# A change to a kernel

A Trainium2 kernel in Tile for eight cores. Each change is traced through the code before it is run; then its result is given, and at the end why.

## The inputs

From the reference program:

~~~python
kernel_name = 'mk_audio_tower_d1_tok_aud1d512_r4_2ed2b3'
~~~

The reference program's inputs, by name, type and shape, before any split over the cores:

~~~text
x: bfloat16 [64, 5000]
L0_tok_weight: bfloat16 [16, 5000, 128]
L0_tok_bias: bfloat16 [16, 128]
L0_tok_mask: bfloat16 [5000, 128]
L0_attn_W_dq: bfloat16 [128, 64]
L0_attn_W_uq: bfloat16 [64, 128]
L0_attn_W_qr: bfloat16 [64, 16]
L0_attn_W_dkv: bfloat16 [128, 85]
L0_attn_W_ukv: bfloat16 [85, 256]
L0_attn_W_kr: bfloat16 [128, 16]
L0_attn_W_o: bfloat16 [128, 128]
L0_attn_q_ln_g: bfloat16 [64]
L0_attn_q_ln_b: bfloat16 [64]
L0_attn_kv_ln_g: bfloat16 [85]
L0_attn_kv_ln_b: bfloat16 [85]
L0_ffn_gate_w: bfloat16 [64, 128]
L0_ffn_w1: bfloat16 [64, 128, 64]
L0_ffn_w3: bfloat16 [64, 128, 64]
L0_ffn_w2: bfloat16 [64, 64, 128]
L0_ffn_sw1: bfloat16 [128, 128]
L0_ffn_sw3: bfloat16 [128, 128]
L0_ffn_sw2: bfloat16 [128, 128]
~~~

## The kernel

This version passes the check below.

~~~python
import ml_dtypes
import numpy as np
from concourse import mybir, bass
A = ("core_a", "core_b", "hbm")
BF = mybir.dt.bfloat16
F32 = mybir.dt.float32
I32 = mybir.dt.int32
OP = mybir.AluOpType
ACT = mybir.ActivationFunctionType
AX = mybir.AxisListType
NEG = -1e30
SC = 1.0 / np.sqrt(18.0)
def input_shard_spec():
    return {
        "x": (None, A),
        "L0_tok_weight": (None, A, None),
        "L0_tok_mask": (A, None),
    }
def _tables():
    t = np.arange(128)
    pos = t % 16
    q = t[:, None] % 32
    k = np.arange(32)[None, :]
    allowed = (q // 16 == k // 16) & (k <= q)
    mb = np.where(allowed, 0.0, NEG).astype(np.float32)
    ut = (t[:, None] < t[None, :]).astype(np.float32)
    sel = np.zeros((128, 128), np.float32)
    for e in range(16):
        sel[e] = (pos == e)
    bt = np.concatenate([mb, mb, ut, sel], 1)
    qt = np.ones((128, 128), np.float32)
    for p in range(128):
        c = p % 32
        if c in (16, 17):
            qt[p] = np.cos(pos)
        elif c in (18, 19):
            qt[p] = np.sin(pos)
    ft = np.concatenate([qt, np.cos(pos)[:, None], np.sin(pos)[:, None]], 1)
    place = np.zeros((32, 384), np.float32)
    for h in range(8):
        for c in range(2):
            place[2 * h + c, 32 * h + 16 + c] = 1.0
            place[16 + 2 * h + c, 32 * h + 18 + c] = 1.0
    low = np.zeros((8, 8 * 128), np.float32)
    for r in range(8):
        low[:r, r * 128:(r + 1) * 128] = 1.0
    b = ml_dtypes.bfloat16
    return bt.astype(b), ft.astype(np.float32), place.astype(b), low.astype(b)
def kernel(tc, ins, outs):
    nc = tc.nc
    out = outs[0]
    W = ins["L0_tok_weight"]
    bt_np, ft_np, place_np, low_np = _tables()
    bt_d = nc.inline_tensor(bt_np)
    ft_d = nc.inline_tensor(ft_np)
    place_d = nc.inline_tensor(place_np)
    low_d = nc.inline_tensor(low_np)
    pid = nc.sync.partition_id()
    ET = mybir.EngineType
    CH = [2, 2, 2, 2, 2, 2, 2, 1, 1]
    with tc.sbuf_pool(name="sb", bufs=1) as sb, \
         tc.psum_pool(name="psh", bufs=1) as psh, \
         tc.psum_pool(name="psm", bufs=2) as psm, \
         tc.manual_schedule(engines={ET.PE, ET.Activation, ET.DVE, ET.SP}):
        def T(shape, dt, name):
            return sb.tile(shape, dt, name=name)
        def misc(dt=F32):
            t = psm.tile([128, 512], F32, name="m")
            return t[:] if dt == F32 else t[:].bitcast(BF)
        dummy = psh.tile([128, 512], F32, name="dummy")
        h_ps = psh.tile([128, 512], F32, name="h")
        h = h_ps[:, 0:128]
        zt = T([128, 128], BF, "zt")
        nc.vector.memset(zt[:], 0.0)
        def warm(n, cols=128):
            r = zt[:] if cols == 128 else zt[:].unsqueeze(1).broadcast_to([128, cols // 128, 128])
            for _ in range(n):
                nc.tensor.matmul(dummy[:, 0:cols], lhsT=zt[:], rhs=r, start=True, stop=True, skip_group_check=True)
        ident = T([128, 128], BF, "ident")
        nc.gpsimd.memset(ident[:], 1.0)
        nc.gpsimd.affine_select(ident[:], ident[:], pattern=[[-1, 128]], compare_op=OP.is_equal,
                                fill=0.0, base=0, channel_multiplier=1)
        ident = ident[:]
        xs = T([64, 625], BF, "xs")
        mk = T([125, 640], BF, "mk")
        nc.sync.dma_start(out=xs[:], in_=ins["x"][:, :])
        nc.scalar.dma_start(out=mk[:], in_=ins["L0_tok_mask"].rearrange("(p j) d -> p (j d)", p=125))
        nc.scalar.preload_act_table_set("natural_log_exp_and_others")
        wt = []
        e0 = 0
        for c, n in enumerate(CH):
            w = T([125, n, 640], BF, "w%d" % c)
            nc.sync.dma_start(out=w[:], in_=W[e0:e0 + n].rearrange("e (p j) d -> p e (j d)", p=125))
            wt.append(w)
            e0 += n
        wraw = T([128, 213], BF, "wraw")
        kr = T([128, 16], BF, "kr")
        ukv = T([85, 256], BF, "ukv")
        uq = T([64, 128], BF, "uq")
        qr = T([64, 16], BF, "qr")
        wo = T([128, 128], BF, "wo")
        gw = T([64, 128], BF, "gw")
        bias = T([16, 128], BF, "bias")
        gbq = T([64, 2], BF, "gbq")
        gbk = T([117, 2], BF, "gbk")
        sw1 = T([128, 128], BF, "sw1")
        sw3 = T([128, 128], BF, "sw3")
        sw2 = T([128, 128], BF, "sw2")
        bt = T([128, 320], BF, "bt")
        ft = T([128, 130], F32, "ft")
        wkr = T([117, 384], BF, "wkr")
        low = T([8, 128], BF, "low")
        nc.gpsimd.memset(gbk[:, 0:1], 1.0)
        nc.gpsimd.memset(gbk[:, 1:2], 0.0)
        pq = nc.gpsimd
        pq.dma_start(out=gbq[:, 0:1], in_=ins["L0_attn_q_ln_g"].rearrange("(p o) -> p o", o=1))
        pq.dma_start(out=gbq[:, 1:2], in_=ins["L0_attn_q_ln_b"].rearrange("(p o) -> p o", o=1))
        pq.dma_start(out=gbk[0:85, 0:1], in_=ins["L0_attn_kv_ln_g"].rearrange("(p o) -> p o", o=1))
        pq.dma_start(out=gbk[0:85, 1:2], in_=ins["L0_attn_kv_ln_b"].rearrange("(p o) -> p o", o=1))
        pq.dma_start(out=kr[:], in_=ins["L0_attn_W_kr"][:, :])
        pq.dma_start(out=qr[:], in_=ins["L0_attn_W_qr"][:, :])
        pq.dma_start(out=bias[:], in_=ins["L0_tok_bias"][:, :])
        pq.dma_start(out=wkr[85:117, :], in_=place_d[:, :])
        dq = nc.sync
        dq.dma_start(out=wraw[:, 0:64], in_=ins["L0_attn_W_dq"][:, :])
        dq.dma_start(out=wraw[:, 64:149], in_=ins["L0_attn_W_dkv"][:, :])
        dq.dma_start(out=ukv[:], in_=ins["L0_attn_W_ukv"][:, :])
        dq.dma_start(out=uq[:], in_=ins["L0_attn_W_uq"][:, :])
        dq.dma_start(out=bt[:], in_=bt_d[:, :])
        dq.dma_start(out=ft[:], in_=ft_d[:, :])
        dq.dma_start(out=wo[:], in_=ins["L0_attn_W_o"][:, :])
        dq.dma_start(out=gw[:], in_=ins["L0_ffn_gate_w"][:, :])
        mb2 = bt[:, 0:64]
        ut = bt[:, 64:192]
        sel = bt[0:16, 192:320]
        qtab = ft[:, 0:128]
        shift = T([128, 128], BF, "shift")
        nc.gpsimd.memset(shift[:], 1.0)
        nc.gpsimd.affine_select(shift[:], shift[:], pattern=[[-1, 128]], compare_op=OP.is_equal,
                                fill=0.0, base=1, channel_multiplier=1)
        zq = T([128, 65], BF, "zq")
        zk = T([128, 118], BF, "zk")
        vv = T([128, 8, 17], BF, "vv")
        G = T([128, 128], BF, "G")
        ones = T([128, 1], BF, "ones")
        eps = T([128, 1], F32, "eps")
        wqr = T([64, 8, 32], BF, "wqr")
        nc.gpsimd.memset(zq[:, 0:1], 1.0)
        nc.gpsimd.memset(zk[:, 0:1], 1.0)
        nc.gpsimd.memset(vv[:, :, 16:17], 1.0)
        nc.gpsimd.memset(G[:], 0.0)
        nc.gpsimd.memset(ones[:], 1.0)
        nc.gpsimd.memset(eps[:], 1e-5)
        nc.gpsimd.memset(wqr[:], 0.0)
        nc.gpsimd.memset(wkr[0:85, :], 0.0)
        cent = T([128, 128], BF, "cent")
        nc.vector.tensor_scalar(cent[:], ident, -1.0 / 128, None, op0=OP.add)
        warm(4, 512)
        xT = T([125, 5, 64], BF, "xT")
        xtp = misc(BF)
        for j in range(5):
            nc.tensor.transpose(xtp[0:125, 64 * j:64 * j + 64], xs[:, j:j + 621:5], ident[0:64, 0:64])
        nc.vector.tensor_copy(xT[:].rearrange("p a b -> p (a b)"), xtp[0:125, 0:320])
        warm(5, 512)
        mine = T([64, 16, 128], BF, "mine")
        aq = T([64, 65], BF, "aq")
        ak = T([117, 118], BF, "ak")
        gbf = T([117, 4], F32, "gbf")
        esel = T([128, 64, 32], BF, "esel")
        krp = kr[:].rearrange("p (h c) -> p h c", c=2)
        def pairs(lo):
            return wraw[:, lo:lo + 16].rearrange("p (h c) -> p h c", c=2)
        e0 = 0
        with tc.psum_pool(name="psw", bufs=4) as psw:
            for c, n in enumerate(CH):
                nc.vector.tensor_tensor(wt[c][:], wt[c][:], mk[:].unsqueeze(1).broadcast_to([125, n, 640]), op=OP.mult)
                acc = psw.tile([64, 512], F32, name="acc")
                for j in range(5):
                    nc.tensor.matmul(acc[:, 0:128 * n], lhsT=xT[:, j, :], rhs=wt[c][:, :, 128 * j:128 * j + 128],
                                     start=(j == 0), stop=(j == 4))
                nc.scalar.copy(mine[:, e0:e0 + n, :].rearrange("p a b -> p (a b)"), acc[:, 0:128 * n])
                e0 += n
                if c == 1:
                    nc.scalar.copy(esel[:, 0:32, :], ident[:, 0:32].unsqueeze(2).broadcast_to([128, 32, 32]))
                if c == 2:
                    nc.scalar.copy(esel[:, 32:64, :], ident[:, 32:64].unsqueeze(2).broadcast_to([128, 32, 32]))
                if c == 5:
                    nc.vector.tensor_copy(gbf[0:64, 0:2], gbq[:])
                    nc.vector.tensor_copy(gbf[:, 2:4], gbk[:])
                    nc.vector.tensor_scalar(aq[:], shift[0:64, 0:65], gbf[0:64, 0:1], None, op0=OP.mult)
                    nc.vector.tensor_copy(aq[:, 0:1], gbq[:, 1:2])
                    nc.vector.tensor_scalar(ak[:], shift[0:117, 0:118], gbf[:, 2:3], None, op0=OP.mult)
                    nc.vector.tensor_copy(ak[:, 0:1], gbk[:, 1:2])
                if c == 6:
                    nc.vector.tensor_copy(wraw[:, 149:165], kr[:])
                    nc.vector.tensor_copy(pairs(165)[:, :, 0:1], krp[:, :, 1:2])
                    nc.vector.tensor_scalar(pairs(165)[:, :, 1:2], krp[:, :, 0:1], -1.0, None, op0=OP.mult)
                    nc.vector.tensor_scalar(wraw[:, 181:197], wraw[:, 165:181], -1.0, None, op0=OP.mult)
                    nc.vector.tensor_copy(wraw[:, 197:213], kr[:])
        every = T([128, 8, 128], BF, "every")
        with tc.collective(replica_groups=[list(range(8))], shared_outs=[every[:]], sems=1) as cc:
            (recv,) = cc.sems
            inc = cc.remote_dma_broadcast_einops(every[:], mine[:].rearrange("p e d -> p (e d)"), remote_sem=recv,
                                                 rearrange="R (S b) (e p) -> S (b e) R p", sizes={"e": 16})
            cc.wait_inc(recv, inc, acquire=[every[:]])
        w1 = [T([128, 16, 64], BF, "w1_%d" % i) for i in range(4)]
        w3 = [T([128, 16, 64], BF, "w3_%d" % i) for i in range(4)]
        w2 = [T([128, 4, 256], BF, "w2_%d" % i) for i in range(4)]
        nc.gpsimd.tensor_copy(w1[0][0:1, 0, 0:1], mine[0:1, 15, 0:1])
        for i in range(4):
            nc.sync.dma_start(out=w1[i][:], in_=ins["L0_ffn_w1"][16 * i:16 * i + 16].rearrange("e d h -> d e h"))
            nc.sync.dma_start(out=w3[i][:], in_=ins["L0_ffn_w3"][16 * i:16 * i + 16].rearrange("e d h -> d e h"))
            nc.sync.dma_start(out=w2[i][:], in_=ins["L0_ffn_w2"][16 * i:16 * i + 16].rearrange(
                "e (h j) d -> (e h) (j d)", j=2).rearrange("(g p) f -> p g f", p=128))
            if i == 0:
                nc.sync.dma_start(out=sw1[:], in_=ins["L0_ffn_sw1"][:, :])
                nc.sync.dma_start(out=sw3[:], in_=ins["L0_ffn_sw3"][:, :])
                nc.sync.dma_start(out=sw2[:], in_=ins["L0_ffn_sw2"][:, :])
                nc.sync.dma_start(out=low[:], in_=low_d[:, bass.ds(pid * 128, 128)])
        nc.gpsimd.tensor_copy(wqr[:, :, 0:16], uq[:].rearrange("p (h c) -> p h c", c=16))
        qr3 = qr[:].rearrange("p (h c) -> p h c", c=2)
        nc.gpsimd.tensor_copy(wqr[:, :, 16:18], qr3)
        nc.gpsimd.tensor_copy(wqr[:, :, 18:20], qr3)
        nc.gpsimd.tensor_copy(wkr[0:85, 0:256].rearrange("p (h c) -> p h c", c=32)[:, :, 0:16],
                              ukv[:, 0:128].rearrange("p (h c) -> p h c", c=16))
        nc.gpsimd.tensor_copy(wkr[0:85, 256:384], ukv[:, 128:256])
        wpp = misc()
        nc.tensor.matmul(wpp[:, 0:213], lhsT=cent[:], rhs=wraw[:], start=True, stop=True)
        wp = T([128, 213], BF, "wp")
        rs = T([128, 2], F32, "rs")
        nc.vector.reduce_sum(rs[:, 0:1], wpp[:, 0:64], axis=AX.X)
        nc.vector.reduce_sum(rs[:, 1:2], wpp[:, 64:149], axis=AX.X)
        nc.vector.tensor_scalar(rs[:, 0:1], rs[:, 0:1], 1.0 / 64, None, op0=OP.mult)
        nc.vector.tensor_scalar(rs[:, 1:2], rs[:, 1:2], 1.0 / 85, None, op0=OP.mult)
        nc.scalar.copy(wp[:, 149:213], wpp[:, 149:213])
        nc.vector.tensor_scalar(wp[:, 0:64], wpp[:, 0:64], rs[:, 0:1], None, op0=OP.subtract)
        nc.vector.tensor_scalar(wp[:, 64:149], wpp[:, 64:149], rs[:, 1:2], None, op0=OP.subtract)
        wqp = misc()
        nc.tensor.matmul(wqp[0:65, 0:256], lhsT=aq[:], rhs=wqr[:].rearrange("p h c -> p (h c)"), start=True, stop=True)
        wq = T([65, 256], BF, "wq")
        nc.scalar.activation(wq[:], wqp[0:65, 0:256], ACT.Copy, scale=float(SC))
        wkp = misc()
        nc.tensor.matmul(wkp[0:118, 0:384], lhsT=ak[:], rhs=wkr[:], start=True, stop=True)
        wk = T([118, 384], BF, "wk")
        nc.scalar.copy(wk[:], wkp[0:118, 0:384])
        warm(8)
        htp = misc()
        nc.tensor.matmul(htp[:, 0:128], lhsT=bias[:], rhs=sel, start=True, stop=False)
        for r in range(8):
            nc.tensor.matmul(htp[:, 0:128], lhsT=every[:, r, :], rhs=ident, start=False, stop=(r == 7))
        hT = T([128, 128], BF, "hT")
        nc.vector.tensor_copy(hT[:], htp[:, 0:128])
        nc.tensor.matmul(h, lhsT=sel, rhs=bias[:], start=True, stop=False, skip_group_check=True)
        def hsum(a, b):
            for r in range(a, b):
                nc.tensor.matmul(h, lhsT=ident, rhs=every[:, r, :], start=False, stop=False, skip_group_check=True)
        hsum(0, 5)
        up = misc()
        nc.tensor.matmul(up[:, 0:213], lhsT=hT[:], rhs=wp[:], start=True, stop=True)
        hsum(5, 8)
        warm(6)
        st = T([128, 3, 6], F32, "st")
        mv = T([128, 3, 2], F32, "mv")
        nc.vector.bn_stats(st[:, 0, :], up[:, 0:64])
        nc.vector.bn_stats(st[:, 1, :], up[:, 64:149])
        nc.vector.bn_stats(st[:, 2, :], h)
        nc.vector.bn_aggr(mv[:, 2, :], st[:, 2, :])
        e1 = T([128, 1], F32, "e1")
        vr = T([128, 3], F32, "vr")
        rr = T([128, 3], F32, "rr")
        nc.vector.bn_aggr(mv[:, 0, :], st[:, 0, :])
        nc.vector.bn_aggr(mv[:, 1, :], st[:, 1, :])
        nc.vector.tensor_scalar(vr[:, 2:3], mv[:, 2, 1:2], 1e-5, None, op0=OP.add)
        nc.vector.tensor_scalar(e1[:], mv[:, 2, 1:2], 1e-5, 1e-5, op0=OP.add, op1=OP.mult)
        nc.vector.tensor_scalar(vr[:, 0:2], mv[:, 0:2, 1], e1[:, 0:1], None, op0=OP.add)
        nc.scalar.activation(rr[:], vr[:], ACT.Ln)
        nc.scalar.activation(rr[:], rr[:], ACT.Exp, scale=-0.5)
        t1 = T([128, 32], F32, "t1")
        xr = T([128, 32], F32, "xr")
        nc.vector.tensor_scalar(t1[:], up[:, 149:181], ft[:, 128:129], None, op0=OP.mult)
        nc.vector.scalar_tensor_tensor(xr[:], up[:, 181:213], ft[:, 129:130], t1[:], op0=OP.mult, op1=OP.add)
        nc.vector.tensor_scalar(zk[:, 1:86], up[:, 64:149], rr[:, 1:2], None, op0=OP.mult)
        nc.scalar.activation(zq[:, 1:65], up[:, 0:64], ACT.Copy, scale=rr[:, 0:1])
        nc.vector.tensor_scalar(zk[:, 86:118], xr[:], rr[:, 2:3], None, op0=OP.mult)
        ztp = misc(BF)
        nc.tensor.transpose(ztp[0:118, 128:256], zk[:], ident)
        nc.tensor.transpose(ztp[0:65, 0:128], zq[:], ident)
        warm(3)
        zqT = T([65, 128], BF, "zqT")
        zkT = T([118, 128], BF, "zkT")
        nc.vector.tensor_copy(zkT[:], ztp[0:118, 128:256])
        nc.vector.tensor_copy(zqT[:], ztp[0:65, 0:128])
        qT = T([128, 2, 128], BF, "qT")
        kT = T([128, 2, 128], BF, "kT")
        with tc.psum_pool(name="pss", bufs=1) as pss:
            sc = pss.tile([128, 4, 512], F32, name="sc")
            for hp in range(4):
                nc.tensor.matmul(sc[:, hp, 0:64], lhsT=ident, rhs=mb2, start=True, stop=False, skip_group_check=True)
            kp = misc()
            qp = misc()
            for g in range(2):
                nc.tensor.matmul(kp[:, 128 * g:128 * g + 128], lhsT=wk[:, 128 * g:128 * g + 128], rhs=zkT[:], start=True, stop=True)
            for g in range(2):
                nc.tensor.matmul(qp[:, 128 * g:128 * g + 128], lhsT=wq[:, 128 * g:128 * g + 128], rhs=zqT[:], start=True, stop=True)
            nc.scalar.copy(kT[:].rearrange("p g t -> p (g t)"), kp[:, 0:256])
            nc.vector.tensor_tensor(qT[:], qp[:, 0:256].rearrange("p (g t) -> p g t", g=2),
                                    qtab.unsqueeze(1).broadcast_to([128, 2, 128]), op=OP.mult)
            vp = misc()
            nc.tensor.matmul(vp[:, 0:128], lhsT=zkT[:], rhs=wk[:, 256:384], start=True, stop=True)
            warm(4)
            for hg in range(2):
                for g in range(4):
                    for hp in range(4):
                        nc.tensor.matmul(sc[32 * g:32 * g + 32, hp, 32 * hg:32 * hg + 32],
                                         lhsT=qT[32 * hp:32 * hp + 32, hg, 32 * g:32 * g + 32],
                                         rhs=kT[32 * hp:32 * hp + 32, hg, 32 * g:32 * g + 32],
                                         start=False, stop=True, skip_group_check=True)
            nc.scalar.copy(vv[:, :, 0:16], vp[:, 0:128].rearrange("p (h c) -> p h c", c=16))
            s4 = sc[:, :, 0:64].rearrange("p a (b k) -> p a b k", b=2)
            mx = T([128, 4, 2], F32, "mx")
            nc.vector.reduce_max(mx[:], s4, axis=AX.X)
            sh = T([128, 4, 2, 32], F32, "sh")
            nc.vector.tensor_tensor(sh[:], s4, mx[:].unsqueeze(3).broadcast_to([128, 4, 2, 32]), op=OP.subtract)
        tp = misc(BF)
        nc.tensor.transpose(tp[:, 0:128], wo[:], ident)
        nc.tensor.transpose(tp[:, 128:192], gw[:], ident[0:64, 0:64])
        warm(16)
        wog = T([128, 192], BF, "wog")
        pe = T([128, 256], BF, "pe")
        nc.scalar.activation(pe[:], sh[:].rearrange("p a b k -> p (a b k)"), ACT.Exp)
        nc.vector.tensor_copy(wog[:], tp[:, 0:192])
        woT = wog[:, 0:128]
        gT = wog[:, 128:192]
        pT = T([128, 256], BF, "pT")
        nc.vector.transpose(pT[:], pe[:])
        op_ = misc()
        o3 = op_[:, 0:136].rearrange("p (h c) -> p h c", c=17)
        for hp in range(4):
            for hg in range(2):
                hh = 4 * hg + hp
                for g in range(4):
                    nc.tensor.matmul(o3[32 * g:32 * g + 32, hh, :],
                                     lhsT=pT[32 * g:32 * g + 32, (hp * 2 + hg) * 32:(hp * 2 + hg) * 32 + 32],
                                     rhs=vv[32 * g:32 * g + 32, hh, :], start=True, stop=True)
        warm(6)
        rec = T([128, 8, 1], F32, "rec")
        nc.vector.reciprocal(rec[:], o3[:, :, 16:17])
        ob = T([128, 8, 16], BF, "ob")
        nc.vector.tensor_tensor(ob[:], o3[:, :, 0:16], rec[:].broadcast_to([128, 8, 16]), op=OP.mult)
        otp = misc(BF)
        nc.tensor.transpose(otp[:, 0:128], ob[:].rearrange("p h c -> p (h c)"), ident)
        warm(3)
        oT = T([128, 128], BF, "oT")
        nc.vector.tensor_copy(oT[:], otp[:, 0:128])
        nc.tensor.matmul(h, lhsT=oT[:], rhs=woT, start=False, stop=False, skip_group_check=True)
        warm(16)
        st2 = T([128, 6], F32, "st2")
        mv2 = T([128, 2], F32, "mv2")
        nc.vector.bn_stats(st2[:], h)
        nc.vector.bn_aggr(mv2[:], st2[:])
        r2 = T([128, 1], F32, "r2")
        nc.scalar.activation(r2[:], mv2[:, 1:2], ACT.Ln, bias=eps[:])
        nc.scalar.activation(r2[:], r2[:], ACT.Exp, scale=-0.5)
        nc.scalar.preload_act_table_set("silu_and_others")
        hc = T([128, 128], BF, "hc")
        nc.vector.tensor_scalar(hc[:], h, mv2[:, 0:1], None, op0=OP.subtract)
        dg = T([128, 128], BF, "dg")
        nc.vector.tensor_scalar(dg[:], ident, r2[:, 0:1], None, op0=OP.mult)
        xtp2 = misc()
        nc.tensor.matmul(xtp2[:, 0:128], lhsT=hc[:], rhs=dg[:], start=True, stop=True)
        warm(4)
        x2T = T([128, 128], BF, "x2T")
        nc.vector.tensor_copy(x2T[:], xtp2[:, 0:128])
        lg = misc()
        nc.tensor.matmul(lg[:, 0:64], lhsT=x2T[:], rhs=gT, start=True, stop=True)
        sg = T([128, 64], F32, "sg")
        nc.scalar.activation(sg[:], lg[:, 0:64], ACT.Tanh, scale=0.5)
        nc.vector.tensor_scalar(sg[:], sg[:], 0.5, 0.5, op0=OP.mult, op1=OP.add)
        m8 = T([128, 8], F32, "m8")
        nc.vector.max(m8[:], sg[:])
        slm = T([128, 64], BF, "slm")
        nc.vector.tensor_scalar(slm[:], sg[:], m8[:, 1:2], None, op0=OP.is_ge)
        gs = T([128, 1], F32, "gs")
        cnt = T([1, 64], BF, "cnt")
        call = T([8, 64], BF, "call")
        val = T([128, 64], F32, "val")
        GT = T([128, 128], BF, "GT")
        tv = T([128, 33, 128], BF, "tv")
        gb = T([128, 16, 128], BF, "gb")
        with tc.psum_pool(name="psf", bufs=2) as psf:
            def gate_up(k, n, l1, l3, dst, act_c=False):
                a_ps = psf.tile([128, 512], F32, name="a")
                c_ps = psf.tile([128, 512], F32, name="c")
                for i in range(n):
                    nc.tensor.matmul(a_ps[:, 128 * i:128 * i + 128], lhsT=l1(i), rhs=x2T[:], start=True, stop=True)
                for i in range(n):
                    nc.tensor.matmul(c_ps[:, 128 * i:128 * i + 128], lhsT=l3(i), rhs=x2T[:], start=True, stop=True)
                s = T([128, 512], BF, "s%d" % k)
                nc.scalar.activation(s[:, 0:128 * n], a_ps[:, 0:128 * n], ACT.Silu)
                if act_c:
                    c_sb = T([128, 512], BF, "c%d" % k)
                    nc.scalar.copy(c_sb[:, 0:128 * n], c_ps[:, 0:128 * n])
                    nc.vector.tensor_tensor(dst, s[:, 0:128 * n], c_sb[:, 0:128 * n], op=OP.mult)
                else:
                    nc.vector.tensor_tensor(dst, s[:, 0:128 * n], c_ps[:, 0:128 * n], op=OP.mult)
            def wcol(w, q, i):
                g = 2 * q + i // 2
                t = w[g // 4]
                e0 = 4 * (g % 4)
                return t[:].rearrange("d e h -> d (e h)")[:, 64 * e0 + i % 2:64 * e0 + 256:2]
            def gu(q, act_c=False):
                gate_up(q, 4, lambda i: wcol(w1, q, i), lambda i: wcol(w3, q, i),
                        tv[:, 4 * q:4 * q + 4, :].rearrange("p a b -> p (a b)"), act_c)
            def gbank(b):
                g_ps = misc()
                for i in range(4):
                    g = 4 * b + i
                    nc.tensor.matmul(g_ps[:, 128 * i:128 * i + 128],
                                     lhsT=esel[:, 4 * g:4 * g + 4, :].rearrange("p e h -> p (e h)"),
                                     rhs=GT[:], start=True, stop=True)
                nc.scalar.copy(gb[:, 4 * b:4 * b + 4, :].rearrange("p a b -> p (a b)"), g_ps)
            def gmul(q, eng):
                tq = tv[:, 4 * q:4 * q + 4, :].rearrange("p (a j) t -> p a j t", j=2)
                eng.tensor_tensor(tq, tq, gb[:, 2 * q:2 * q + 2, :].unsqueeze(2).broadcast_to([128, 2, 2, 128]), op=OP.mult)
            def down(q):
                for i in range(4):
                    g = 2 * q + i // 2
                    nc.tensor.matmul(h, lhsT=tv[:, 4 * q + i, :], rhs=w2[g // 4][:, g % 4, 128 * (i % 2):128 * (i % 2) + 128],
                                     start=False, stop=(q == 7 and i == 3), skip_group_check=True)
            cp = misc()
            gate_up(8, 1, lambda i: sw1[:], lambda i: sw3[:], tv[:, 32, :])
            nc.tensor.matmul(cp[0:1, 0:64], lhsT=ones[:], rhs=slm[:], start=True, stop=True)
            nc.scalar.copy(cnt[:], cp[0:1, 0:64])
            with tc.collective(replica_groups=[list(range(8))], shared_outs=[call[:]], sems=1) as cc:
                (recv,) = cc.sems
                inc = cc.remote_dma_broadcast_einops(call[:], cnt[:], remote_sem=recv, repeat="R p f -> S (R p) f")
                cc.wait_inc(recv, inc, acquire=[call[:]])
            gu(0)
            nc.tensor.matmul(h, lhsT=tv[:, 32, :], rhs=sw2[:], start=False, stop=False, skip_group_check=True)
            nc.vector.tensor_scalar(gs[:], m8[:, 0:1], m8[:, 1:2], 1e-20, op0=OP.add, op1=OP.add)
            nc.vector.reciprocal(gs[:], gs[:])
            nc.vector.tensor_scalar(sg[:], sg[:], gs[:, 0:1], 2.5, op0=OP.mult, op1=OP.mult)
            pp = misc()
            nc.tensor.matmul(pp[:, 0:64], lhsT=ut, rhs=slm[:], start=True, stop=False)
            gu(1)
            gu(2)
            gu(3)
            nc.tensor.matmul(pp[:, 0:64], lhsT=low[:], rhs=call[:], start=False, stop=True)
            nc.vector.scalar_tensor_tensor(val[:], pp[:, 0:64], 256.0, slm[:], op0=OP.is_lt, op1=OP.mult)
            nc.vector.tensor_tensor(G[:, 0:64], val[:], sg[:], op=OP.mult)
            gtp = misc(BF)
            nc.tensor.transpose(gtp[:, 0:128], G[:], ident)
            nc.vector.tensor_copy(GT[:], gtp[:, 0:128])
            gu(4)
            gbank(0)
            gbank(1)
            gmul(0, nc.vector)
            gmul(1, nc.gpsimd)
            gu(5)
            gbank(2)
            down(0)
            gmul(2, nc.vector)
            gmul(3, nc.gpsimd)
            gu(6)
            gbank(3)
            down(1)
            down(2)
            gmul(4, nc.vector)
            gmul(5, nc.vector)
            gu(7)
            down(3)
            down(4)
            down(5)
            gmul(6, nc.vector)
            down(6)
            gmul(7, nc.vector)
            down(7)
        ho = T([128, 128], BF, "ho")
        nc.vector.tensor_copy(ho[:], h)
        fin = T([128, 1024], BF, "fin")
        with tc.collective(replica_groups=[list(range(8))], shared_outs=[fin[:]], sems=1) as cc:
            (recv,) = cc.sems
            inc = cc.remote_dma_broadcast_einops(fin[:], ho[:], remote_sem=recv, repeat="R (a b) c -> S (R a) (b c)", sizes={"b": 8})
            cc.wait_inc(recv, inc, acquire=[fin[:]])
        nc.sync.dma_start(out=out[:, :, :].rearrange("b e p -> (b e p)").rearrange("(p f) -> p f", p=128), in_=fin[:])
~~~

## The check

Each version is built for the chip and then run in the instruction-level simulator with its race detector on. The run must end, and the outputs must be finite and agree with the reference within bounds. A version can fail by a data race, a semaphore race, a deadlock, NaN or inf, wrong values, a read of memory that it has not written, or a refusal by the build. The simulator fills memory that was never written with NaN and refuses most reads of bytes that still belong to an earlier tile. Tile gives a tile its slot at its first write; tiles of one tag take their slots in the order in which the code first writes them, while other ready work may be reordered; a deadlock over slots is found when the kernel is built.

## Change 1, to the kernel above

~~~diff
--- before.py
+++ after.py
@@ -24,10 +24,7 @@
     allowed = (q // 16 == k // 16) & (k <= q)
     mb = np.where(allowed, 0.0, NEG).astype(np.float32)
     ut = (t[:, None] < t[None, :]).astype(np.float32)
-    sel = np.zeros((128, 128), np.float32)
-    for e in range(16):
-        sel[e] = (pos == e)
-    bt = np.concatenate([mb, mb, ut, sel], 1)
+    bt = np.concatenate([mb, mb, ut], 1)
     qt = np.ones((128, 128), np.float32)
     for p in range(128):
         c = p % 32
@@ -61,7 +58,7 @@
     with tc.sbuf_pool(name="sb", bufs=1) as sb, \
          tc.psum_pool(name="psh", bufs=1) as psh, \
          tc.psum_pool(name="psm", bufs=2) as psm, \
-         tc.manual_schedule(engines={ET.PE, ET.Activation, ET.DVE, ET.SP}):
+         tc.manual_schedule(engines={ET.PE, ET.Activation, ET.DVE, ET.SP, ET.Pool}):
         def T(shape, dt, name):
             return sb.tile(shape, dt, name=name)
         def misc(dt=F32):
@@ -83,8 +80,6 @@
         ident = ident[:]
         xs = T([64, 625], BF, "xs")
         mk = T([125, 640], BF, "mk")
-        nc.sync.dma_start(out=xs[:], in_=ins["x"][:, :])
-        nc.scalar.dma_start(out=mk[:], in_=ins["L0_tok_mask"].rearrange("(p j) d -> p (j d)", p=125))
         nc.scalar.preload_act_table_set("natural_log_exp_and_others")
         wt = []
         e0 = 0
@@ -93,6 +88,9 @@
             nc.sync.dma_start(out=w[:], in_=W[e0:e0 + n].rearrange("e (p j) d -> p e (j d)", p=125))
             wt.append(w)
             e0 += n
+            if c == 0:
+                nc.sync.dma_start(out=mk[:], in_=ins["L0_tok_mask"].rearrange("(p j) d -> p (j d)", p=125))
+                nc.sync.dma_start(out=xs[:], in_=ins["x"][:, :])
         wraw = T([128, 213], BF, "wraw")
         kr = T([128, 16], BF, "kr")
         ukv = T([85, 256], BF, "ukv")
@@ -100,26 +98,51 @@
         qr = T([64, 16], BF, "qr")
         wo = T([128, 128], BF, "wo")
         gw = T([64, 128], BF, "gw")
-        bias = T([16, 128], BF, "bias")
+        bias = T([128, 128], BF, "bias")
         gbq = T([64, 2], BF, "gbq")
         gbk = T([117, 2], BF, "gbk")
         sw1 = T([128, 128], BF, "sw1")
         sw3 = T([128, 128], BF, "sw3")
         sw2 = T([128, 128], BF, "sw2")
-        bt = T([128, 320], BF, "bt")
+        bt = T([128, 192], BF, "bt")
         ft = T([128, 130], F32, "ft")
         wkr = T([117, 384], BF, "wkr")
         low = T([8, 128], BF, "low")
-        nc.gpsimd.memset(gbk[:, 0:1], 1.0)
-        nc.gpsimd.memset(gbk[:, 1:2], 0.0)
+        shift = T([128, 128], BF, "shift")
+        zq = T([128, 65], BF, "zq")
+        zk = T([128, 118], BF, "zk")
+        vv = T([128, 8, 17], BF, "vv")
+        G = T([128, 128], BF, "G")
+        ones = T([128, 1], BF, "ones")
+        eps = T([128, 1], F32, "eps")
+        wqr = T([64, 8, 32], BF, "wqr")
+        aq = T([64, 65], BF, "aq")
+        ak = T([117, 118], BF, "ak")
+        gbf = T([117, 4], F32, "gbf")
         pq = nc.gpsimd
+        pq.memset(bias[:], 0.0)
+        pq.dma_start(out=bias[0:16, :], in_=ins["L0_tok_bias"][:, :])
+        pq.memset(gbk[:, 0:1], 1.0)
+        pq.memset(gbk[:, 1:2], 0.0)
+        pq.memset(shift[:], 1.0)
+        pq.affine_select(shift[:], shift[:], pattern=[[-1, 128]], compare_op=OP.is_equal,
+                         fill=0.0, base=1, channel_multiplier=1)
+        pq.memset(zq[:, 0:1], 1.0)
+        pq.memset(zk[:, 0:1], 1.0)
+        pq.memset(vv[:, :, 16:17], 1.0)
+        pq.memset(G[:], 0.0)
+        pq.memset(ones[:], 1.0)
+        pq.memset(eps[:], 1e-5)
+        pq.memset(wqr[:], 0.0)
+        pq.memset(wkr[0:85, :], 0.0)
+        bias8 = T([128, 128], BF, "bias8")
+        pq.tensor_scalar(bias8[:], bias[:], 0.125, None, op0=OP.mult)
         pq.dma_start(out=gbq[:, 0:1], in_=ins["L0_attn_q_ln_g"].rearrange("(p o) -> p o", o=1))
         pq.dma_start(out=gbq[:, 1:2], in_=ins["L0_attn_q_ln_b"].rearrange("(p o) -> p o", o=1))
         pq.dma_start(out=gbk[0:85, 0:1], in_=ins["L0_attn_kv_ln_g"].rearrange("(p o) -> p o", o=1))
         pq.dma_start(out=gbk[0:85, 1:2], in_=ins["L0_attn_kv_ln_b"].rearrange("(p o) -> p o", o=1))
         pq.dma_start(out=kr[:], in_=ins["L0_attn_W_kr"][:, :])
         pq.dma_start(out=qr[:], in_=ins["L0_attn_W_qr"][:, :])
-        pq.dma_start(out=bias[:], in_=ins["L0_tok_bias"][:, :])
         pq.dma_start(out=wkr[85:117, :], in_=place_d[:, :])
         dq = nc.sync
         dq.dma_start(out=wraw[:, 0:64], in_=ins["L0_attn_W_dq"][:, :])
@@ -132,40 +155,16 @@
         dq.dma_start(out=gw[:], in_=ins["L0_ffn_gate_w"][:, :])
         mb2 = bt[:, 0:64]
         ut = bt[:, 64:192]
-        sel = bt[0:16, 192:320]
         qtab = ft[:, 0:128]
-        shift = T([128, 128], BF, "shift")
-        nc.gpsimd.memset(shift[:], 1.0)
-        nc.gpsimd.affine_select(shift[:], shift[:], pattern=[[-1, 128]], compare_op=OP.is_equal,
-                                fill=0.0, base=1, channel_multiplier=1)
-        zq = T([128, 65], BF, "zq")
-        zk = T([128, 118], BF, "zk")
-        vv = T([128, 8, 17], BF, "vv")
-        G = T([128, 128], BF, "G")
-        ones = T([128, 1], BF, "ones")
-        eps = T([128, 1], F32, "eps")
-        wqr = T([64, 8, 32], BF, "wqr")
-        nc.gpsimd.memset(zq[:, 0:1], 1.0)
-        nc.gpsimd.memset(zk[:, 0:1], 1.0)
-        nc.gpsimd.memset(vv[:, :, 16:17], 1.0)
-        nc.gpsimd.memset(G[:], 0.0)
-        nc.gpsimd.memset(ones[:], 1.0)
-        nc.gpsimd.memset(eps[:], 1e-5)
-        nc.gpsimd.memset(wqr[:], 0.0)
-        nc.gpsimd.memset(wkr[0:85, :], 0.0)
         cent = T([128, 128], BF, "cent")
         nc.vector.tensor_scalar(cent[:], ident, -1.0 / 128, None, op0=OP.add)
-        warm(4, 512)
+        warm(5, 512)
         xT = T([125, 5, 64], BF, "xT")
         xtp = misc(BF)
         for j in range(5):
             nc.tensor.transpose(xtp[0:125, 64 * j:64 * j + 64], xs[:, j:j + 621:5], ident[0:64, 0:64])
-        nc.vector.tensor_copy(xT[:].rearrange("p a b -> p (a b)"), xtp[0:125, 0:320])
-        warm(5, 512)
-        mine = T([64, 16, 128], BF, "mine")
-        aq = T([64, 65], BF, "aq")
-        ak = T([117, 118], BF, "ak")
-        gbf = T([117, 4], F32, "gbf")
+        nc.scalar.copy(xT[:].rearrange("p a b -> p (a b)"), xtp[0:125, 0:320])
+        mine = T([128, 64, 16], BF, "mine")
         esel = T([128, 64, 32], BF, "esel")
         krp = kr[:].rearrange("p (h c) -> p h c", c=2)
         def pairs(lo):
@@ -174,39 +173,37 @@
         with tc.psum_pool(name="psw", bufs=4) as psw:
             for c, n in enumerate(CH):
                 nc.vector.tensor_tensor(wt[c][:], wt[c][:], mk[:].unsqueeze(1).broadcast_to([125, n, 640]), op=OP.mult)
-                acc = psw.tile([64, 512], F32, name="acc")
-                for j in range(5):
-                    nc.tensor.matmul(acc[:, 0:128 * n], lhsT=xT[:, j, :], rhs=wt[c][:, :, 128 * j:128 * j + 128],
-                                     start=(j == 0), stop=(j == 4))
-                nc.scalar.copy(mine[:, e0:e0 + n, :].rearrange("p a b -> p (a b)"), acc[:, 0:128 * n])
+                acc = psw.tile([128, 512], F32, name="acc")
+                for i in range(n):
+                    for j in range(5):
+                        nc.tensor.matmul(acc[:, 64 * i:64 * i + 64], lhsT=wt[c][:, i, 128 * j:128 * j + 128], rhs=xT[:, j, :],
+                                         start=(j == 0), stop=False, skip_group_check=True)
+                    nc.tensor.matmul(acc[:, 64 * i:64 * i + 64], lhsT=bias8[:], rhs=ident[:, e0 + i:e0 + i + 1].broadcast_to([128, 64]),
+                                     start=False, stop=True, skip_group_check=True)
+                warm(4 if n == 2 else 2)
+                nc.scalar.copy(mine[:, :, e0:e0 + n], acc[:, 0:64 * n].rearrange("p (e b) -> p b e", e=n))
                 e0 += n
                 if c == 1:
                     nc.scalar.copy(esel[:, 0:32, :], ident[:, 0:32].unsqueeze(2).broadcast_to([128, 32, 32]))
-                if c == 2:
+                if c == 3:
                     nc.scalar.copy(esel[:, 32:64, :], ident[:, 32:64].unsqueeze(2).broadcast_to([128, 32, 32]))
-                if c == 5:
-                    nc.vector.tensor_copy(gbf[0:64, 0:2], gbq[:])
-                    nc.vector.tensor_copy(gbf[:, 2:4], gbk[:])
-                    nc.vector.tensor_scalar(aq[:], shift[0:64, 0:65], gbf[0:64, 0:1], None, op0=OP.mult)
-                    nc.vector.tensor_copy(aq[:, 0:1], gbq[:, 1:2])
-                    nc.vector.tensor_scalar(ak[:], shift[0:117, 0:118], gbf[:, 2:3], None, op0=OP.mult)
-                    nc.vector.tensor_copy(ak[:, 0:1], gbk[:, 1:2])
-                if c == 6:
-                    nc.vector.tensor_copy(wraw[:, 149:165], kr[:])
-                    nc.vector.tensor_copy(pairs(165)[:, :, 0:1], krp[:, :, 1:2])
-                    nc.vector.tensor_scalar(pairs(165)[:, :, 1:2], krp[:, :, 0:1], -1.0, None, op0=OP.mult)
-                    nc.vector.tensor_scalar(wraw[:, 181:197], wraw[:, 165:181], -1.0, None, op0=OP.mult)
-                    nc.vector.tensor_copy(wraw[:, 197:213], kr[:])
         every = T([128, 8, 128], BF, "every")
         with tc.collective(replica_groups=[list(range(8))], shared_outs=[every[:]], sems=1) as cc:
             (recv,) = cc.sems
-            inc = cc.remote_dma_broadcast_einops(every[:], mine[:].rearrange("p e d -> p (e d)"), remote_sem=recv,
-                                                 rearrange="R (S b) (e p) -> S (b e) R p", sizes={"e": 16})
+            inc = cc.remote_dma_broadcast_einops(every[:], mine[:].rearrange("p b e -> p (b e)"), remote_sem=recv,
+                                                 rearrange="R p (S f) -> S p R f")
+            w1 = [T([128, 16, 64], BF, "w1_%d" % i) for i in range(4)]
+            w3 = [T([128, 16, 64], BF, "w3_%d" % i) for i in range(4)]
+            w2 = [T([128, 4, 256], BF, "w2_%d" % i) for i in range(4)]
+            nc.gpsimd.tensor_copy(w1[0][0:1, 0, 0:1], mine[0:1, 0, 15:16])
+            nc.gpsimd.tensor_copy(wkr[0:85, 0:256].rearrange("p (h c) -> p h c", c=32)[:, :, 0:16],
+                                  ukv[:, 0:128].rearrange("p (h c) -> p h c", c=16))
+            nc.gpsimd.tensor_copy(wkr[0:85, 256:384], ukv[:, 128:256])
+            nc.gpsimd.tensor_copy(wqr[:, :, 0:16], uq[:].rearrange("p (h c) -> p h c", c=16))
+            qr3 = qr[:].rearrange("p (h c) -> p h c", c=2)
+            nc.gpsimd.tensor_copy(wqr[:, :, 16:18], qr3)
+            nc.gpsimd.tensor_copy(wqr[:, :, 18:20], qr3)
             cc.wait_inc(recv, inc, acquire=[every[:]])
-        w1 = [T([128, 16, 64], BF, "w1_%d" % i) for i in range(4)]
-        w3 = [T([128, 16, 64], BF, "w3_%d" % i) for i in range(4)]
-        w2 = [T([128, 4, 256], BF, "w2_%d" % i) for i in range(4)]
-        nc.gpsimd.tensor_copy(w1[0][0:1, 0, 0:1], mine[0:1, 15, 0:1])
         for i in range(4):
             nc.sync.dma_start(out=w1[i][:], in_=ins["L0_ffn_w1"][16 * i:16 * i + 16].rearrange("e d h -> d e h"))
             nc.sync.dma_start(out=w3[i][:], in_=ins["L0_ffn_w3"][16 * i:16 * i + 16].rearrange("e d h -> d e h"))
@@ -217,13 +214,18 @@
                 nc.sync.dma_start(out=sw3[:], in_=ins["L0_ffn_sw3"][:, :])
                 nc.sync.dma_start(out=sw2[:], in_=ins["L0_ffn_sw2"][:, :])
                 nc.sync.dma_start(out=low[:], in_=low_d[:, bass.ds(pid * 128, 128)])
-        nc.gpsimd.tensor_copy(wqr[:, :, 0:16], uq[:].rearrange("p (h c) -> p h c", c=16))
-        qr3 = qr[:].rearrange("p (h c) -> p h c", c=2)
-        nc.gpsimd.tensor_copy(wqr[:, :, 16:18], qr3)
-        nc.gpsimd.tensor_copy(wqr[:, :, 18:20], qr3)
-        nc.gpsimd.tensor_copy(wkr[0:85, 0:256].rearrange("p (h c) -> p h c", c=32)[:, :, 0:16],
-                              ukv[:, 0:128].rearrange("p (h c) -> p h c", c=16))
-        nc.gpsimd.tensor_copy(wkr[0:85, 256:384], ukv[:, 128:256])
+        nc.vector.tensor_copy(wraw[:, 149:165], kr[:])
+        nc.vector.tensor_copy(pairs(165)[:, :, 0:1], krp[:, :, 1:2])
+        nc.vector.tensor_scalar(pairs(165)[:, :, 1:2], krp[:, :, 0:1], -1.0, None, op0=OP.mult)
+        nc.vector.tensor_scalar(pairs(181)[:, :, 0:1], krp[:, :, 1:2], -1.0, None, op0=OP.mult)
+        nc.vector.tensor_copy(pairs(181)[:, :, 1:2], krp[:, :, 0:1])
+        nc.vector.tensor_copy(wraw[:, 197:213], kr[:])
+        nc.vector.tensor_copy(gbf[0:64, 0:2], gbq[:])
+        nc.vector.tensor_copy(gbf[:, 2:4], gbk[:])
+        nc.vector.tensor_scalar(ak[:], shift[0:117, 0:118], gbf[:, 2:3], None, op0=OP.mult)
+        nc.vector.tensor_copy(ak[:, 0:1], gbk[:, 1:2])
+        nc.vector.tensor_scalar(aq[:], shift[0:64, 0:65], gbf[0:64, 0:1], None, op0=OP.mult)
+        nc.vector.tensor_copy(aq[:, 0:1], gbq[:, 1:2])
         wpp = misc()
         nc.tensor.matmul(wpp[:, 0:213], lhsT=cent[:], rhs=wraw[:], start=True, stop=True)
         wp = T([128, 213], BF, "wp")
@@ -232,56 +234,53 @@
         nc.vector.reduce_sum(rs[:, 1:2], wpp[:, 64:149], axis=AX.X)
         nc.vector.tensor_scalar(rs[:, 0:1], rs[:, 0:1], 1.0 / 64, None, op0=OP.mult)
         nc.vector.tensor_scalar(rs[:, 1:2], rs[:, 1:2], 1.0 / 85, None, op0=OP.mult)
-        nc.scalar.copy(wp[:, 149:213], wpp[:, 149:213])
         nc.vector.tensor_scalar(wp[:, 0:64], wpp[:, 0:64], rs[:, 0:1], None, op0=OP.subtract)
         nc.vector.tensor_scalar(wp[:, 64:149], wpp[:, 64:149], rs[:, 1:2], None, op0=OP.subtract)
+        nc.vector.tensor_copy(wp[:, 149:213], wpp[:, 149:213])
+        wkp = misc()
+        nc.tensor.matmul(wkp[0:118, 0:384], lhsT=ak[:], rhs=wkr[:], start=True, stop=True)
+        wk = T([118, 384], BF, "wk")
+        nc.scalar.copy(wk[:], wkp[0:118, 0:384])
         wqp = misc()
         nc.tensor.matmul(wqp[0:65, 0:256], lhsT=aq[:], rhs=wqr[:].rearrange("p h c -> p (h c)"), start=True, stop=True)
         wq = T([65, 256], BF, "wq")
         nc.scalar.activation(wq[:], wqp[0:65, 0:256], ACT.Copy, scale=float(SC))
-        wkp = misc()
-        nc.tensor.matmul(wkp[0:118, 0:384], lhsT=ak[:], rhs=wkr[:], start=True, stop=True)
-        wk = T([118, 384], BF, "wk")
-        nc.scalar.copy(wk[:], wkp[0:118, 0:384])
-        warm(8)
-        htp = misc()
-        nc.tensor.matmul(htp[:, 0:128], lhsT=bias[:], rhs=sel, start=True, stop=False)
+        tp = misc(BF)
+        nc.tensor.transpose(tp[:, 0:128], wo[:], ident)
+        nc.tensor.transpose(tp[:, 128:192], gw[:], ident[0:64, 0:64])
+        wog = T([128, 192], BF, "wog")
+        nc.scalar.copy(wog[:], tp[:, 0:192])
+        woT = wog[:, 0:128]
+        gT = wog[:, 128:192]
+        warm(6)
         for r in range(8):
-            nc.tensor.matmul(htp[:, 0:128], lhsT=every[:, r, :], rhs=ident, start=False, stop=(r == 7))
-        hT = T([128, 128], BF, "hT")
-        nc.vector.tensor_copy(hT[:], htp[:, 0:128])
-        nc.tensor.matmul(h, lhsT=sel, rhs=bias[:], start=True, stop=False, skip_group_check=True)
-        def hsum(a, b):
-            for r in range(a, b):
-                nc.tensor.matmul(h, lhsT=ident, rhs=every[:, r, :], start=False, stop=False, skip_group_check=True)
-        hsum(0, 5)
+            nc.tensor.matmul(h, lhsT=every[:, r, :], rhs=ident, start=(r == 0), stop=False, skip_group_check=True)
         up = misc()
-        nc.tensor.matmul(up[:, 0:213], lhsT=hT[:], rhs=wp[:], start=True, stop=True)
-        hsum(5, 8)
-        warm(6)
+        for r in range(8):
+            nc.tensor.matmul(up[:, 0:213], lhsT=every[:, r, :], rhs=wp[:], start=(r == 0), stop=(r == 7))
+        warm(10)
         st = T([128, 3, 6], F32, "st")
         mv = T([128, 3, 2], F32, "mv")
+        e1 = T([128, 1], F32, "e1")
+        rr = T([128, 3], F32, "rr")
+        t1 = T([128, 32], F32, "t1")
+        xr = T([128, 32], F32, "xr")
+        nc.vector.bn_stats(st[:, 2, :], h)
+        nc.vector.bn_aggr(mv[:, 2, :], st[:, 2, :])
+        nc.vector.tensor_scalar(e1[:], mv[:, 2, 1:2], 1e-5, 1e-5, op0=OP.add, op1=OP.mult)
+        nc.scalar.activation(rr[:, 2:3], mv[:, 2, 1:2], ACT.Ln, bias=eps[:])
+        nc.scalar.activation(rr[:, 2:3], rr[:, 2:3], ACT.Exp, scale=-0.5)
         nc.vector.bn_stats(st[:, 0, :], up[:, 0:64])
         nc.vector.bn_stats(st[:, 1, :], up[:, 64:149])
-        nc.vector.bn_stats(st[:, 2, :], h)
-        nc.vector.bn_aggr(mv[:, 2, :], st[:, 2, :])
-        e1 = T([128, 1], F32, "e1")
-        vr = T([128, 3], F32, "vr")
-        rr = T([128, 3], F32, "rr")
         nc.vector.bn_aggr(mv[:, 0, :], st[:, 0, :])
         nc.vector.bn_aggr(mv[:, 1, :], st[:, 1, :])
-        nc.vector.tensor_scalar(vr[:, 2:3], mv[:, 2, 1:2], 1e-5, None, op0=OP.add)
-        nc.vector.tensor_scalar(e1[:], mv[:, 2, 1:2], 1e-5, 1e-5, op0=OP.add, op1=OP.mult)
-        nc.vector.tensor_scalar(vr[:, 0:2], mv[:, 0:2, 1], e1[:, 0:1], None, op0=OP.add)
-        nc.scalar.activation(rr[:], vr[:], ACT.Ln)
-        nc.scalar.activation(rr[:], rr[:], ACT.Exp, scale=-0.5)
-        t1 = T([128, 32], F32, "t1")
-        xr = T([128, 32], F32, "xr")
+        nc.scalar.activation(rr[:, 0:2], mv[:, 0:2, 1], ACT.Ln, bias=e1[:])
+        nc.scalar.activation(rr[:, 0:2], rr[:, 0:2], ACT.Exp, scale=-0.5)
         nc.vector.tensor_scalar(t1[:], up[:, 149:181], ft[:, 128:129], None, op0=OP.mult)
         nc.vector.scalar_tensor_tensor(xr[:], up[:, 181:213], ft[:, 129:130], t1[:], op0=OP.mult, op1=OP.add)
+        nc.vector.tensor_scalar(zk[:, 86:118], xr[:], rr[:, 2:3], None, op0=OP.mult)
         nc.vector.tensor_scalar(zk[:, 1:86], up[:, 64:149], rr[:, 1:2], None, op0=OP.mult)
         nc.scalar.activation(zq[:, 1:65], up[:, 0:64], ACT.Copy, scale=rr[:, 0:1])
-        nc.vector.tensor_scalar(zk[:, 86:118], xr[:], rr[:, 2:3], None, op0=OP.mult)
         ztp = misc(BF)
         nc.tensor.transpose(ztp[0:118, 128:256], zk[:], ident)
         nc.tensor.transpose(ztp[0:65, 0:128], zq[:], ident)
@@ -321,16 +320,9 @@
             nc.vector.reduce_max(mx[:], s4, axis=AX.X)
             sh = T([128, 4, 2, 32], F32, "sh")
             nc.vector.tensor_tensor(sh[:], s4, mx[:].unsqueeze(3).broadcast_to([128, 4, 2, 32]), op=OP.subtract)
-        tp = misc(BF)
-        nc.tensor.transpose(tp[:, 0:128], wo[:], ident)
-        nc.tensor.transpose(tp[:, 128:192], gw[:], ident[0:64, 0:64])
         warm(16)
-        wog = T([128, 192], BF, "wog")
         pe = T([128, 256], BF, "pe")
         nc.scalar.activation(pe[:], sh[:].rearrange("p a b k -> p (a b k)"), ACT.Exp)
-        nc.vector.tensor_copy(wog[:], tp[:, 0:192])
-        woT = wog[:, 0:128]
-        gT = wog[:, 128:192]
         pT = T([128, 256], BF, "pT")
         nc.vector.transpose(pT[:], pe[:])
         op_ = misc()
@@ -422,11 +414,11 @@
             def gmul(q, eng):
                 tq = tv[:, 4 * q:4 * q + 4, :].rearrange("p (a j) t -> p a j t", j=2)
                 eng.tensor_tensor(tq, tq, gb[:, 2 * q:2 * q + 2, :].unsqueeze(2).broadcast_to([128, 2, 2, 128]), op=OP.mult)
-            def down(q):
+            def down(q, last=False):
                 for i in range(4):
                     g = 2 * q + i // 2
                     nc.tensor.matmul(h, lhsT=tv[:, 4 * q + i, :], rhs=w2[g // 4][:, g % 4, 128 * (i % 2):128 * (i % 2) + 128],
-                                     start=False, stop=(q == 7 and i == 3), skip_group_check=True)
+                                     start=False, stop=(last and i == 3), skip_group_check=True)
             cp = misc()
             gate_up(8, 1, lambda i: sw1[:], lambda i: sw3[:], tv[:, 32, :])
             nc.tensor.matmul(cp[0:1, 0:64], lhsT=ones[:], rhs=slm[:], start=True, stop=True)
@@ -435,51 +427,55 @@
                 (recv,) = cc.sems
                 inc = cc.remote_dma_broadcast_einops(call[:], cnt[:], remote_sem=recv, repeat="R p f -> S (R p) f")
                 cc.wait_inc(recv, inc, acquire=[call[:]])
-            gu(0)
-            nc.tensor.matmul(h, lhsT=tv[:, 32, :], rhs=sw2[:], start=False, stop=False, skip_group_check=True)
+            gu(0, True)
             nc.vector.tensor_scalar(gs[:], m8[:, 0:1], m8[:, 1:2], 1e-20, op0=OP.add, op1=OP.add)
-            nc.vector.reciprocal(gs[:], gs[:])
-            nc.vector.tensor_scalar(sg[:], sg[:], gs[:, 0:1], 2.5, op0=OP.mult, op1=OP.mult)
             pp = misc()
             nc.tensor.matmul(pp[:, 0:64], lhsT=ut, rhs=slm[:], start=True, stop=False)
-            gu(1)
+            gu(1, True)
+            nc.vector.reciprocal(gs[:], gs[:])
             gu(2)
             gu(3)
+            nc.vector.tensor_scalar(sg[:], sg[:], gs[:, 0:1], 2.5, op0=OP.mult, op1=OP.mult)
+            gu(4)
             nc.tensor.matmul(pp[:, 0:64], lhsT=low[:], rhs=call[:], start=False, stop=True)
             nc.vector.scalar_tensor_tensor(val[:], pp[:, 0:64], 256.0, slm[:], op0=OP.is_lt, op1=OP.mult)
             nc.vector.tensor_tensor(G[:, 0:64], val[:], sg[:], op=OP.mult)
+            gu(5)
             gtp = misc(BF)
             nc.tensor.transpose(gtp[:, 0:128], G[:], ident)
-            nc.vector.tensor_copy(GT[:], gtp[:, 0:128])
-            gu(4)
+            nc.scalar.copy(GT[:], gtp[:, 0:128])
             gbank(0)
+            gu(6)
             gbank(1)
             gmul(0, nc.vector)
             gmul(1, nc.gpsimd)
-            gu(5)
             gbank(2)
+            nc.tensor.matmul(h, lhsT=tv[:, 32, :], rhs=sw2[:], start=False, stop=False, skip_group_check=True)
             down(0)
+            gu(7)
             gmul(2, nc.vector)
             gmul(3, nc.gpsimd)
-            gu(6)
             gbank(3)
-            down(1)
             down(2)
             gmul(4, nc.vector)
+            down(1)
+            down(4)
             gmul(5, nc.vector)
-            gu(7)
-            down(3)
-            down(4)
             down(5)
             gmul(6, nc.vector)
+            down(3)
             down(6)
             gmul(7, nc.vector)
-            down(7)
+            down(7, True)
         ho = T([128, 128], BF, "ho")
         nc.vector.tensor_copy(ho[:], h)
-        fin = T([128, 1024], BF, "fin")
-        with tc.collective(replica_groups=[list(range(8))], shared_outs=[fin[:]], sems=1) as cc:
-            (recv,) = cc.sems
-            inc = cc.remote_dma_broadcast_einops(fin[:], ho[:], remote_sem=recv, repeat="R (a b) c -> S (R a) (b c)", sizes={"b": 8})
-            cc.wait_inc(recv, inc, acquire=[fin[:]])
-        nc.sync.dma_start(out=out[:, :, :].rearrange("b e p -> (b e p)").rearrange("(p f) -> p f", p=128), in_=fin[:])
+        fin = [T([64, 1024], BF, "fin%d" % k) for k in range(2)]
+        o4 = out[:, :, :].rearrange("b e p -> (b e p)").rearrange("(r k a f) -> k r a f", r=8, k=2, a=8)
+        with tc.collective(replica_groups=[list(range(8))], shared_outs=[f[:] for f in fin], sems=2) as cc:
+            for k in range(2):
+                inc = cc.remote_dma_broadcast_einops(fin[k][:], ho[64 * k:64 * k + 64, :], remote_sem=cc.sems[k],
+                                                     repeat="R (a b) c -> S (R a) (b c)", sizes={"b": 8})
+            for k in range(2):
+                cc.wait_inc(cc.sems[k], inc, acquire=[fin[k][:]])
+        for k in range(2):
+            nc.sync.dma_start(out=o4[k].rearrange("r a f -> (r a) f") if False else o4[k], in_=fin[k][:])
~~~

### Trace

1. Hunks in order.
 - `bt` loses `sel`: 320 to 192 columns.
 - `ET.Pool` joins `manual_schedule`.
 - The `mk` load moves to `nc.sync`, and the `mk` and `xs` loads now stand after `w0`.
 - `bias` becomes [128,128]; `bias8` is new; the Pool setup block is reordered.
 - `xT` is evacuated by ScalarE; `mine` becomes [128,64,16]; operands of the weight matmuls are swapped, with a bias matmul per expert.
 - `every` gets a new einops; Pool copies sit between broadcast and wait.
 - `wraw`, `gbf`, `aq`, `ak` work moves after the loads; `wp`, `wk`, `wq`, `wog` are reordered on tag `m`.
 - `h` and `up` accumulate directly from `every`; the norm statistics are split.
 - The FFN sequence is reordered, with `act_c=True` twice.
 - `fin` becomes two [64,1024] tiles, two semaphores, two output DMAs.

2. Table: `mb`, `mb`, `ut` give 32+32+128=192, matching `bt` [128,192], `mb2` 0:64 and `ut` 64:192. Both users of `sel` (the `htp` and `h` bias matmuls) are removed, so no stale name remains.

3. Is `bias8` fully written before its first read? `pq.memset(bias[:], 0.0)` covers 128 rows, then the DMA overwrites rows 0:16, then `pq.tensor_scalar(bias8[:], bias[:], 0.125, ...)`. Tile derives the memset-to-DMA and DMA-to-multiply waits from the overlapping bytes. The operands are in SBUF, legal for Pool. Rows 16 to 127 are zero, not NaN.

4. Weight loop, c=0, n=2: for i=0, five matmuls put [128 d, 64 b] into columns 0:64; lhsT `wt[0][:,0,128j:...]` is [125,128], rhs `xT[:, j, :]` is [125,64]. Then the bias matmul contracts `bias8` [e,d] with column e0+i of `ident`, adding bias[e0+i,d]/8. Eight cores sum to one bias. Does i=1's start damage i=0? The Trainium skill's PSUM page says `first_mm` clears bits of the whole bank, not data. The group of columns 0:64 is finished by then, so its data stays. Middle c=4 uses e0=8, last c=8 uses e0=15, n=1, columns 0:64. `acc` is one 2 KiB bank; psh 2 + psm 2 + psw 4 = 8 banks.

5. `mine[:, :, e0:e0+n]` is [128,64,n]; the source is `acc[:, 0:64n]` as "p (e b) -> p b e", also [128,64,n]. The slices 0:2 to 15:16 cover all 16 experts. The broadcast splits b*16+e into S of 8 and f of 128: core S gets b = 8S..8S+7, token 16b+e, with position t%16=e. That agrees with `pos`. `every` is [d, R, token].

6. `h`: lhsT `every[:, r, :]`, rhs `ident` gives [token, d], start only at r=0. `up` uses the same lhsT with `wp`, its own bank. Both get the bias. The later `h` additions keep start=False, and `warm` writes the `dummy` bank only, so nothing clears the bits of `h`.

7. Could ordered Pool hang? Its queue runs setup, first broadcast, the copy from `mine`, weight copies, then `wait_inc`. The copies need `mine`, `ukv`, `uq`, `qr`, none depending on `every`. SP loads `ukv` and `uq` before `w1`, and `w1[0]`'s load waits for the one-element Pool copy, which sits before the wait. Later `gmul(1)` and `gmul(3)` need `gb` and `tv`, produced after the `call` broadcast in every queue. No backward edge appears.

8. `wraw`: `pairs(165)` = [k1,-k0]; formerly 181:197 was its negative, [-k1,k0]. The new lines write exactly [-k1] and [k0]. `aq` and `ak` take the shifted diagonal, then column 0 is overwritten, same order as before. 149:213 of `wp` now comes from DVE, with one PSUM input.

9. Tag `m`, two slots: xtp, wpp, wkp, wqp, tp, up, ztp, kp, qp, vp, op_, otp, xtp2, lg, cp, pp, gtp, gbanks. `up` likely takes the slot after wqp, freed by the `wq` copy; `ztp` takes tp's, freed by the `wog` copy; kp waits for up's last readers `zk`/`zq`, which precede the transposes anyway. In the FFN, gtp takes cp's slot, gbank(0) takes pp's after `val`, gbank(1) takes gtp's after the `GT` copy. No tile waits on a later one.

10. Statistics: `rr[:,2]` = exp(-0.5 ln(var+`eps`)); `rr[:,0:2]` uses bias `e1` = (var+1e-5)*1e-5, as the removed `vr` did. `eps` is set by Pool early.

11. FFN: gmul(q) reads gb 2q,2q+1, i.e. bank q//2. gmul(0),(1) follow gbank(0); (2),(3) follow gbank(1); (4),(5) follow gbank(2); (6),(7) follow gbank(3). The downs run 0,2,1,4,5,3,6,7, each after its gmul, with stop on the last. The scaling of `sg` comes after `slm` and before `G`. psf has tags a and c, 2 each: 4 banks, total 8.

12. Final gather: `ho[64k:64k+64, :]` is [64,128]; a=8, b=8, giving 64 rows of 1024. `fin[k]` row 8r+a holds tokens 64k+8a..+7 of core r. Output index (r k a f) with f=131072/128=1024 matches. Each semaphore has its own increments; both broadcasts have the same form, so the shared `inc` value fits.

13. Is the last DMA legal? The conditional picks `o4[k]`, shape [8,8,1024], strides 16384, 1024, 1. Source `fin[k][:]` is [64,1024]. Both have 65536 elements in the same row-major order. Every other plain DMA here has equal shapes on its two sides, so this one depends on the builder accepting equal counts with a different split. The DMA page describes copies whose two sides' dims are split differently, so the hardware admits them; it does not state the builder's shape test. The SBUF side keeps its partitions in dim 0, so addressing is sound. No printed line refuses it.

14. Weighing: data flow, banks, slots and order all close. The riskiest new access is the output DMA with shape [8,8,1024] against [64,1024]; its element order matches, and a build refusal there is the main residual. The forecast is a pass, with that doubt.

Verdict before the run: it passes the check (chance of passing: 72 in 100).

### Result

The version passed the check.

## Why change 1 passed

A near version read memory that it had not written, or went out of bounds:

~~~text
concourse.bass_interp.WorkerFailure: Worker process crashed during simulation: 1 (exit code 1), 2 (exit code 1), 3 (exit code 1), 4 (exit code 1), 5 (exit code 1), 6 (exit code 1), 7 (exit code 1), 8 (exit code 1)
Worker 1 raised RuntimeError: Attempt to read data for sbuf tensor bias8_213 (id: 49) accessed memory that's uninitialized
(The other workers' errors are in this exception's `raised`, and on stderr.)
~~~

From that version to this one:

~~~diff
--- before.py
+++ after.py
@@ -136,4 +136,6 @@
         pq.memset(wqr[:], 0.0)
         pq.memset(wkr[0:85, :], 0.0)
+        bias8 = T([128, 128], BF, "bias8")
+        pq.tensor_scalar(bias8[:], bias[:], 0.125, None, op0=OP.mult)
         pq.dma_start(out=gbq[:, 0:1], in_=ins["L0_attn_q_ln_g"].rearrange("(p o) -> p o", o=1))
         pq.dma_start(out=gbq[:, 1:2], in_=ins["L0_attn_q_ln_b"].rearrange("(p o) -> p o", o=1))
@@ -163,5 +165,4 @@
             nc.tensor.transpose(xtp[0:125, 64 * j:64 * j + 64], xs[:, j:j + 621:5], ident[0:64, 0:64])
         nc.scalar.copy(xT[:].rearrange("p a b -> p (a b)"), xtp[0:125, 0:320])
-        bias8 = T([128, 128], BF, "bias8")
         mine = T([128, 64, 16], BF, "mine")
         esel = T([128, 64, 32], BF, "esel")
@@ -173,6 +174,4 @@
             for c, n in enumerate(CH):
                 nc.vector.tensor_tensor(wt[c][:], wt[c][:], mk[:].unsqueeze(1).broadcast_to([125, n, 640]), op=OP.mult)
-                if c == 1:
-                    nc.vector.tensor_scalar(bias8[:], bias[:], 0.125, None, op0=OP.mult)
                 acc = psw.tile([128, 512], F32, name="acc")
                 for i in range(n):
~~~

The easiest place to break was the new `bias8` tile. Every expert's column group in the weight loop reads it through `lhsT=bias8[:]`, beginning with c=0, i=0. Here `pq.tensor_scalar(bias8[:], bias[:], 0.125, None, op0=OP.mult)` stands in the setup block, before the loop. The code therefore has a writer for all 128 rows before the first matmul, and Tile orders that read after the write. Its input is complete too: `pq.memset(bias[:], 0.0)` fills 128 rows and the DMA then replaces rows 0:16.

The near version created the tile just before `mine` and wrote it only under `if c == 1:` on VectorE. The trip c=0 had already issued its two matmuls with `lhsT=bias8[:]`. A read placed in the code before any write has no write to wait for, and the message names exactly that tile: `bias8_213`, "accessed memory that's uninitialized". The deciding rule comes from the message and the stated check: a matmul may not read never-written bytes.

The other risks close as well: the `m` tiles take their slots in code order, `h` and `up` each start once at r=0, and the `fin` halves match `o4[k]` element for element.

On a chip. No chip run of this version is shown, and a pass in the simulator leaves that open.

The trace in hindsight. Step 3 decided it, by tracing the writers of `bias` and `bias8`. Step 9 holds if the `m` tiles are released in the order of its list: with two slots and eighteen listed names in order, wqp is 4th, tp 5th, up 6th, ztp 7th and kp 8th, so `up` then reuses wqp's slot, `ztp` tp's and kp up's; cp is 15th, pp 16th, gtp 17th and gbank(0) 18th, so those pairings hold too. Step 7 is false where it lists `wait_inc` as something the Pool queue runs: by default `cc.wait_inc` executes nothing and holds no engine, and this core's later accesses to `every` wait for the count. Its conclusion that Pool does not hang stands, since each core's broadcast stands ahead of the Pool copies in its Pool queue and does not itself wait for the count of `every`. Step 13's doubt about the [8,8,1024] against [64,1024] output DMA is settled: the build accepted it.

To carry over. When a change adds a tile that a loop reads on every trip, check that its write stands in the code before the first trip's read, not under a condition that a later trip meets.
